# A change to a kernel

A Trainium2 kernel in raw Bass. Each change is traced through the code before it is run; then its result is given, and at the end why.

## The inputs

From the reference program:

~~~python
kernel_name = 'mk_lm_tower_d1_tok_ids1024_r4_e821d6'
~~~

The reference program's inputs, by name, type and shape:

~~~text
x: int32 [8, 512]
L0_tok_codebook: float32 [2048, 256]
L0_tok_W1: float32 [256, 1024]
L0_tok_b1: float32 [1024]
L0_tok_W2: float32 [1024, 256]
L0_tok_b2: float32 [256]
L0_attn_Wq: float32 [128, 1024]
L0_attn_Wk: float32 [128, 256]
L0_attn_Wv: float32 [128, 256]
L0_attn_Wo: float32 [1024, 256]
L0_attn_q_phase_angle: float32 [16]
L0_attn_alibi_log_slopes: float32 [16]
L0_ffn_U1: float32 [256, 64]
L0_ffn_V1: float32 [64, 1024]
L0_ffn_b1: float32 [1024]
L0_ffn_U2: float32 [1024, 64]
L0_ffn_V2: float32 [64, 256]
L0_ffn_b2: float32 [256]
~~~

## The kernel

This version passes the check below. Parts that the changes do not touch are left out, as marked.

~~~python
import concourse.bass as bass
from concourse import mybir
from contextlib import ExitStack
F32 = mybir.dt.float32
F32R = mybir.dt.float32r
I32 = mybir.dt.int32
U32 = mybir.dt.uint32
ALU = mybir.AluOpType
ACT = mybir.ActivationFunctionType
P = 128
ROWS, DIM, HID = 2048, 256, 1024
B, T = 8, 512
NT = T // P
HEADS, D, KVH = 16, 64, 4
REP = HEADS // KVH
PAIRS = HEADS // 2
RANK, FF = 64, 1024
KD = DIM // P
KH = HID // P
KF = FF // P
EPS = 1e-5
TRI = T * (NT + 1) // 2
ROW = DIM + P + KVH * D
MASKED = 1e30
LEAST_SLOPE = 1e-10
Q_AT = {3: 0, 0: 512, 2: 640, 1: 1024}
K_AT = {0: 0, 1: 512, 3: 896, 2: 1024}
Q_ORDER = (3, 2, 0, 1)
UNITS = ((3,), (2, 0), (1,))
UNIT_AT = {3: 0, 2: 0, 0: 384, 1: 0}
UNIT_OF = {3: 0, 2: 1, 0: 1, 1: 2}
UNIT_DONE = (1, 3, 4)
def lm_tower(nc, x, codebook, W1, b1, W2, b2, Wq, Wk, Wv, Wo, angle, log_slope, U1, V1, c1, U2, V2, c2, out):
    table = nc.dram_tensor("token_table", (ROWS, ROW), F32, kind="Internal").ap()
    early_rows = nc.dram_tensor("early_rows", (ROWS, DIM + P), F32, kind="Internal").ap()
    early_values = nc.dram_tensor("early_values", (ROWS, KVH * D), F32, kind="Internal").ap()
    with ExitStack() as ctx:
        def sem(name):
            return ctx.enter_context(nc.semaphore(name))
        def sb(name, shape, dt=F32):
            return ctx.enter_context(nc.sbuf_tensor(name, shape, dt))
        ident = sb("ident", [P, P])
        causal = sb("causal", [P, TRI])
        slope = sb("slope", [P, HEADS])
# ... lines 45 to 59 left out
        scratch = sb("scratch", [P, T])
        tokens = [scratch[:, t * P:(t + 1) * P] for t in range(NT)]
        vals = xn
        ps = ctx.enter_context(nc.psum_tensor("ps", [P, 8 * 512], F32))
        def bank(n):
            return ps[:, n * 512:(n + 1) * 512]
        with ExitStack() as part:
# ... lines 67 to 69 left out
def token_table(nc, part, env):
    g = env
    bank, ident, causal, slope = g["bank"], g["ident"], g["causal"], g["slope"]
    def sem(name):
        return part.enter_context(nc.semaphore(name))
    def sb(name, shape, dt=F32):
        return part.enter_context(nc.sbuf_tensor(name, shape, dt))
    CH = 512
    NC = ROWS // CH
    STEPS = NC * KH
    BEHIND, HID_RING = 2, 4
    w1_f, w2_f = sb("w1_f", [P, KD, HID]), sb("w2_f", [P, KH, DIM])
    w1_hi, w1_lo = sb("w1_hi", [P, KD, HID], F32R), sb("w1_lo", [P, KD, HID], F32R)
# ... lines 83 to 87 left out
    ang, turns_i, turns = sb("ang", [P, HEADS]), sb("turns_i", [P, HEADS], I32), sb("turns", [P, HEADS])
    sin_t, half, cos_t, inv = sb("sin_t", [P, HEADS]), sb("half", [P, HEADS]), sb("cos_t", [P, HEADS]), sb("inv", [P, HEADS])
    ls = sb("ls", [P, HEADS])
# ... lines 91 to 95 left out
    made = sb("made", [P, NT, DIM + P])
    row_stats, row_mv = sb("row_stats", [P, NT, 6]), sb("row_mv", [P, NT, 2])
    var, guess, tmp, power = (sb("row_var", [P, NT]), sb("row_guess", [P, NT]), sb("row_tmp", [P, NT]),
                              sb("row_power", [P, NT]))
    tok_hi, tok_lo, wv_hi, wv_lo, tokens, vals = (g["tok_hi"], g["tok_lo"], g["wv_hi"], g["wv_lo"], g["tokens"],
                                                  g["vals"])
    w1_in, w2_in = [sem(f"w1_in{k}") for k in range(KD)], [sem(f"w2_in{k}") for k in range(4)]
    rows_in, b_in = [sem(f"rows_in{n}") for n in range(2)], sem("b_in")
    ang_in, wq_in, rest_in, idx_in, early_in = sem("ang_in"), sem("wq_in"), sem("rest_in"), sem("idx_in"), sem("early_in")
    w1_high, w1_low, w2_high, w2_low, wv_low = (sem("w1_high"), sem("w1_low"), sem("w2_high"), sem("w2_low"),
                                                sem("wv_low"))
    ident_done, pool_step, v_step, trig_in, trig_out = (sem("ident_done"), sem("pool_step"), sem("v_step"),
                                                        sem("trig_in"), sem("trig_out"))
# ... lines 109 to 112 left out
    row_half, row_kept = sem("row_half"), sem("row_kept")
# ... lines 114 to 117 left out
    def hid_bank(n):
        return bank(n % 2)
    def ct_bank(k):
        return bank(2 + k)
    def row_bank(t):
        return bank(4 + t)[:, 0:DIM]
    def twice(t, n):
        return t.rearrange("p (n d) -> p n d", n=n).unsqueeze(2).broadcast_to([P, n, 2, D])
    flat = lambda t: t[:, :, :].rearrange("p a b -> p (a b)")
    halves = {6: (wv_hi, wv_lo, wv_f[:, :]),
              7: (g["wk_hi"][:, :, :, :], g["wk_lo"][:, :, :, :], twice(wk_f[:, :], KVH)),
              8: (g["u1_hi"][:, :, :, :], g["u1_lo"][:, :, :, :], twice(flat(u1_f), KD)),
              9: (g["v1_hi"][:, :], g["v1_lo"][:, :], v1_f[:, :]),
              10: (g["v2_hi"][:, :], g["v2_lo"][:, :], v2_f[:, :]),
              11: (g["wo_hi"][:, 0:4, :], g["wo_lo"][:, 0:4, :], wo_f[:, 0:4, :]),
              12: (g["wo_hi"][:, 4:8, :], g["wo_lo"][:, 4:8, :], wo_f[:, 4:8, :])}
    TURN_AT, VALUES_AT = 5, 7
    with nc.Block() as block:
        @block.sync
        def _(sp):
            def load_rows(i):
                if i >= 2:
                    sp.wait_ge(ct_full, KD * (i - 1))
                sp.dma_start(rows[:, i % 2, :, :], g["codebook"][i * CH:(i + 1) * CH, :].rearrange("(t p) n -> p t n", p=P))\
                    .then_inc(rows_in[i % 2], 16)
            load_rows(0)
            for k in range(KD):
                sp.dma_start(w1_f[:, k, :], g["W1"][k * P:(k + 1) * P, :]).then_inc(w1_in[k], 16)
                if k == 0:
                    sp.dma_start(b1_col[:, :], g["b1"].rearrange("(k p) -> p k", p=P), allow_slow_non_contiguous=True)\
                        .then_inc(b_in, 16)
            for k in range(4):
                sp.dma_start(w2_f[:, 2 * k:2 * k + 2, :], g["W2"][2 * k * P:(2 * k + 2) * P, :]
                             .rearrange("(k p) n -> p k n", p=P)).then_inc(w2_in[k], 16)
            sp.dma_start(b2_row[:, :], g["b2"].partition_broadcast(P)).then_inc(b_in, 16)
            for i in range(1, NC):
                load_rows(i)
            for i in range(NC):
                of_chunk = lambda t: t[i * CH:(i + 1) * CH, :].rearrange("(t p) n -> p t n", p=P)
                sp.wait_ge(pos_normed, i + 1)
                sp.dma_start(of_chunk(g["early_rows"]), made[:, :, :]).then_inc(early_in, 16)
                sp.dma_start(of_chunk(g["table"])[:, :, 0:DIM + P], made[:, :, :]).then_inc(g["left_in"], 16)
                if i < NC - 1:
                    sp.wait_ge(v_kept, 2 * i + 2)
                    sp.dma_start(of_chunk(g["early_values"]), vals[:, :, :]).then_inc(g["values_in"], 16)
                    sp.dma_start(of_chunk(g["table"])[:, :, DIM + P:ROW], vals[:, :, :]).then_inc(g["right_in"], 16)
            sp.wait_ge(idx_in, 16)
            sp.wait_ge(early_in, 16 * NC)
        @block.gpsimd
        def _(pool):
            steps = [0]
            def step(ins):
                steps[0] += 1
                ins.then_inc(pool_step, 1)
                pool.wait_ge(pool_step, steps[0])
            step(pool.memset(ident[:, :], 0.0))
            pool.affine_select(out=ident[:, :], in_=ident[:, :], compare_op=ALU.not_equal, fill=1.0, base=0,
                               pattern=[[-1, P]], channel_multiplier=1).then_inc(ident_done, 1)
            pool.dma_start(ang[:, :], g["angle"].partition_broadcast(P)).then_inc(ang_in, 16)
            pool.dma_start(ls[:, :], g["log_slope"].partition_broadcast(P)).then_inc(ang_in, 16)
            step(pool.iota(key_i, pattern=[[1, T]], base=0, channel_multiplier=0))
            for q in range(NT):
                n = P * (q + 1)
                step(pool.tensor_copy(causal[:, Q_AT[q]:Q_AT[q] + n], key_i[:, 0:n]))
                step(pool.affine_select(out=causal[:, Q_AT[q]:Q_AT[q] + n], in_=causal[:, Q_AT[q]:Q_AT[q] + n],
                                        compare_op=ALU.is_ge, fill=MASKED, base=P * q, pattern=[[-1, n]],
                                        channel_multiplier=1))
            pool.memset(power[:, :], -0.5).then_inc(half_set, 1)
            pool.wait_ge(w1_in[KD - 1], 16)
            pool.dma_start(wq_f[:, :], g["Wq"]).then_inc(wq_in, 16)
            pool.dma_start(wk_f[:, :], g["Wk"]).then_inc(rest_in, 16)
            pool.dma_start(wv_f[:, :], g["Wv"]).then_inc(rest_in, 16)
            pool.dma_start(u1_f[:, :, :], g["U1"].rearrange("(k p) n -> p k n", p=P)).then_inc(rest_in, 16)
            pool.dma_start(v1_f[0:RANK, :], g["V1"]).then_inc(rest_in, 16)
            pool.dma_start(v1_f[RANK:P, :], g["V1"]).then_inc(rest_in, 16)
            pool.dma_start(g["u2"][:, :, :], g["U2"].rearrange("(k p) n -> p k n", p=P)).then_inc(rest_in, 16)
            pool.dma_start(v2_f[0:RANK, :], g["V2"]).then_inc(rest_in, 16)
            pool.dma_start(v2_f[RANK:P, :], g["V2"]).then_inc(rest_in, 16)
            pool.dma_start(wo_f[:, :, :], g["Wo"].rearrange("(k p) n -> p k n", p=P)).then_inc(rest_in, 16)
            pool.dma_start(g["c1_col"][:, :], g["c1"].rearrange("(k p) -> p k", p=P), allow_slow_non_contiguous=True).then_inc(rest_in, 16)
            pool.dma_start(g["c2_row"][:, :], g["c2"].partition_broadcast(P)).then_inc(rest_in, 16)
            pool.dma_start(g["idx"][:, :, :], g["x"].rearrange("b (t p) -> p b t", p=P),
                           allow_slow_non_contiguous=True).then_inc(idx_in, 16)
            pool.wait_ge(half_set, 1)
            for i in range(NC):
                pool.wait_ge(var_done, i + 1)
                pool.tensor_tensor(guess[:, :], var[:, :], power[:, :], ALU.pow).then_inc(guess_done, 1)
        @block.scalar
        def _(act):
            def ct_highs(i):
                for k in range(KD):
                    act.wait_ge(ct_full, KD * i + k + 1)
                    if i >= 2:
                        act.wait_ge(hid_full, KH * (i - 1))
                    act.activation(ct_hi[:, i % 2, k, :], ct_bank(k), ACT.Copy).then_inc(ct_high, 1)
            def tok_highs(i):
                act.wait_ge(tok_full, i + 1)
                if i >= 1:
                    act.wait_ge(v_full, 2 * i)
                act.activation(tok_hi, ct_bank(0), ACT.Copy).then_inc(tok_high, 1)
            def keep_values(i):
                if i >= 1:
                    act.wait_ge(g["values_in"], 16 * i)
                    act.wait_ge(g["right_in"], 16 * i)
                for n in range(2):
                    act.wait_ge(v_full, 2 * i + n + 1)
                    act.activation(vals[:, 2 * n:2 * n + 2, :], ct_bank(1 - n).rearrange("p (t c) -> p t c", t=2),
                                   ACT.Copy).then_inc(v_kept, 1)
            ct_highs(0)
            for k in range(KD):
                act.wait_ge(w1_in[k], 16)
                act.activation(w1_hi[:, k, :], w1_f[:, k, :], ACT.Copy).then_inc(w1_high, 1)
            act.wait_ge(trig_in, 1)
            act.activation(sin_t[:, :], ang[:, :], ACT.Sin).then_inc(trig_out, 1)
            act.activation(half[:, :], ang[:, :], ACT.Sin, scale=0.5).then_inc(trig_out, 1)
            act.activation(slope[:, :], ls[:, :], ACT.Exp).then_inc(trig_out, 1)
            for n in range(STEPS):
                i, m = divmod(n, KH)
                if n < 4:
                    act.wait_ge(w2_in[n], 16)
                    act.activation(w2_hi[:, 2 * n:2 * n + 2, :], w2_f[:, 2 * n:2 * n + 2, :], ACT.Copy).then_inc(w2_high, 1)
                if n == 0:
                    act.wait_ge(b_in, 32)
                act.wait_ge(hid_full, n + 1)
                if n >= 2:
                    act.wait_ge(hid_low, n - 1)
                act.activation(hid[:, n % 2, :], hid_bank(n), ACT.Gelu_apprx_tanh, bias=b1_col[:, m:m + 1])\
                    .then_inc(hid_made, 1)
                if n >= HID_RING:
                    act.wait_ge(hid_used, n - HID_RING + 1)
                act.wait_ge(hid_made, n + 1)
                act.activation(hid_hi[:, n % HID_RING, :], hid[:, n % 2, :], ACT.Copy).then_inc(hid_high, 1)
                if m == 3 and i + 1 < NC:
                    ct_highs(i + 1)
                if i >= 1 and m == TURN_AT:
                    tok_highs(i - 1)
                if i >= 1 and m == VALUES_AT:
                    keep_values(i - 1)
                if n in halves:
                    hi, _, full = halves[n]
                    act.wait_ge(rest_in, 16 * 11)
                    act.activation(hi, full, ACT.Copy).then_inc(rest_high, 1)
        @block.vector
        def _(dve):
            steps = [0]
            def step(ins):
                steps[0] += 1
                ins.then_inc(v_step, 1)
                dve.wait_ge(v_step, steps[0])
            def ct_lows(i):
                for k in range(KD):
                    dve.wait_ge(ct_high, KD * i + k + 1)
                    dve.tensor_tensor(ct_lo[:, i % 2, k, :], ct_bank(k), ct_hi[:, i % 2, k, :].bitcast(F32), ALU.subtract)\
                        .then_inc(ct_low, 1)
            def keep_rows(i):
                for n in range(2):
                    if i >= 1:
                        dve.wait_ge(early_in, 16 * i)
                        dve.wait_ge(g["left_in"], 16 * i)
                    if n == 0:
                        dve.wait_ge(row_half, i + 1)
                    else:
                        dve.wait_ge(hid_used, KH * (i + 1))
                    both = g["ps"][:, (4 + 2 * n) * 512:(6 + 2 * n) * 512].rearrange("p (t c) -> p t c", t=2)[:, :, 0:DIM]
                    dve.tensor_tensor(made[:, 2 * n:2 * n + 2, 0:DIM], both,
                                      b2_row[:, :].unsqueeze(1).broadcast_to([P, 2, DIM]), ALU.add).then_inc(row_kept, 1)
            def norm_front(i):
                dve.wait_ge(row_kept, 2 * i + 2)
                if i >= 1:
                    dve.wait_ge(guess_done, i)
                for t in range(NT):
                    ins = dve.bn_stats(row_stats[:, t, :], made[:, t, 0:DIM])
                step(ins)
                for t in range(NT):
                    ins = dve.bn_aggr(row_mv[:, t, :], row_stats[:, t, :])
                step(ins)
                dve.tensor_scalar(var[:, :], row_mv[:, :, 1], EPS, None, ALU.add).then_inc(var_done, 1)
# ... lines 295 to 310 left out
            def tok_lows(i):
                dve.wait_ge(tok_high, i + 1)
                dve.tensor_tensor(tok_lo, ct_bank(0), tok_hi.bitcast(F32), ALU.subtract).then_inc(tok_low, 1)
            pairs = lambda t, e: t[:, :].rearrange("p (h d e) -> p h d e", h=HEADS, e=2)[:, :, :, e]
            wide = lambda t: t[:, :].unsqueeze(2).broadcast_to([P, HEADS, D // 2])
            ct_lows(0)
            dve.wait_ge(ang_in, 32)
            step(dve.tensor_scalar(turns_i[:, :], ang[:, :], 0.15915494309189535, None, ALU.mult))
            step(dve.tensor_copy(turns[:, :], turns_i[:, :]))
            for part_of_turn in (6.28125, 1.93500518798828125e-3, 3.01991598e-7):
                step(dve.scalar_tensor_tensor(ang[:, :], turns[:, :], -part_of_turn, ang[:, :], ALU.mult, ALU.add))
            dve.tensor_scalar(ang[:, :], ang[:, :], 3.1415925, -3.1415925, ALU.min, ALU.max).then_inc(trig_in, 1)
            for k in range(KD):
                dve.wait_ge(w1_high, k + 1)
                dve.tensor_tensor(w1_lo[:, k, :], w1_f[:, k, :], w1_hi[:, k, :].bitcast(F32), ALU.subtract)\
                    .then_inc(w1_low, 1)
            for n in range(STEPS):
                i, m = divmod(n, KH)
                if n < 4:
# ... lines 330 to 336 left out
                dve.tensor_tensor(hid_lo[:, n % HID_RING, :], hid[:, n % 2, :], hid_hi[:, n % HID_RING, :].bitcast(F32),
                                  ALU.subtract).then_inc(hid_low, 1)
                if i >= 1 and m == BEHIND - 1:
                    keep_rows(i - 1)
# ... lines 341 to 385 left out
        def _(pe):
            def turn_rows(i):
                pe.wait_ge(rows_in[i % 2], 16 * (i // 2 + 1))
                if i >= 1:
                    pe.wait_ge(ct_low, KD * i)
                if i >= 3:
                    pe.wait_ge(v_kept, 2 * (i - 2))
                for k in range(KD):
                    for t in range(NT):
                        mm = pe.transpose(ct_bank(k)[:, t * P:(t + 1) * P], rows[:, i % 2, t, k * P:(k + 1) * P], ident[:, :])
                    mm.then_inc(ct_full, 1)
            def first_product(n):
                i, m = divmod(n, KH)
                if m == 0:
                    pe.wait_ge(ct_low, KD * (i + 1))
                if n >= 2:
                    pe.wait_ge(hid_made, n - 1)
                cols = slice(m * P, (m + 1) * P)
                for k in range(KD):
                    if n == 0:
                        pe.wait_ge(w1_low, k + 1)
                    pe.matmul(hid_bank(n), w1_hi[:, k, cols], ct_hi[:, i % 2, k, :], start=k == 0, stop=False)
                    pe.matmul(hid_bank(n), w1_lo[:, k, cols], ct_hi[:, i % 2, k, :], start=False, stop=False)
                    mm = pe.matmul(hid_bank(n), w1_hi[:, k, cols], ct_lo[:, i % 2, k, :], start=False, stop=k == KD - 1)
                mm.then_inc(hid_full, 1)
            def second_product(n):
# ... lines 412 to 415 left out
                for t in range(NT):
                    if m == 0 and i >= 1:
                        pe.wait_ge(row_kept, 2 * (i - 1) + t // 2 + 1)
                    at = slice(t * P, (t + 1) * P)
                    hi, lo = hid_hi[:, n % HID_RING, at], hid_lo[:, n % HID_RING, at]
# ... lines 421 to 426 left out
            def turn_tokens(i):
                pe.wait_ge(tok_normed, i + 1)
                pe.wait_ge(ct_low, KD * min(i + 3, NC))
                for t in range(NT):
                    mm = pe.transpose(ct_bank(0)[:, t * P:(t + 1) * P], tokens[t], ident[:, :])
                mm.then_inc(tok_full, 1)
            def make_values(i):
                pe.wait_ge(tok_low, i + 1)
                pe.wait_ge(wv_low, 1)
                for t in range(NT):
                    dst = ct_bank(1 - t // 2)[:, t % 2 * DIM:(t % 2 + 1) * DIM]
                    at = slice(t * P, (t + 1) * P)
                    pe.matmul(dst, tok_hi[:, at], wv_hi, start=True, stop=False)
                    pe.matmul(dst, tok_lo[:, at], wv_hi, start=False, stop=False)
                    mm = pe.matmul(dst, tok_hi[:, at], wv_lo, start=False, stop=True)
                    if t % 2 == 1:
                        mm.then_inc(v_full, 1)
# ... lines 444 to 456 left out
ALL = B * HEADS
SLOTS = ALL + HEADS
O_RING = 10
FF_RING = 4
LAG = 2
P_RING = LAG + 1
def first(s):
    i, j = divmod(s, HEADS)
    out = []
    if s % 2 == 0 and s // 2 + 1 < ALL // 2:
        out.append(("q", s // 2 + 1, 0))
    if s % 4 == 1 and (s + 3) // 4 < ALL // REP:
        out.append(("k", (s + 3) // 4, 0))
    if i + 1 < B and j == 7:
        out.append(("x", i + 1, 0))
    return out
def second(s):
    i, j = divmod(s, HEADS)
    out = []
    if i >= 1:
        b = i - 1
        if b < B - 1 and 1 + LAG <= j < 1 + LAG + NT:
            out.append(("w", b, j - 1 - LAG))
        if s == ALL + 1 + LAG:
            out += [("w", b, 0), ("w", b, 1)]
        if j == 8 + LAG:
            out += [("y", b, 0), ("y", b, 1)]
        if j == 9 + LAG:
            out.append(("u", b, 0))
        if j == 10 + LAG:
            out += [("f", b, 0), ("f", b, 1), ("f", b, 2), ("f", b, 3), ("g", b, 0), ("g", b, 1), ("f", b, 4), ("f", b, 5),
                    ("g", b, 2), ("g", b, 3), ("f", b, 6), ("f", b, 7)] + [("g", b, m) for m in range(4, KF)]
        if j == 13 + LAG:
            out += [("d", b, 0), ("d", b, 1)]
    return out
def two_banks():
    out = []
    for s in range(SLOTS):
        out += [("s", s, j) for j in range(len(UNITS))] * (s < ALL)
        out += [use for use in second(s) if use[0] == "f"]
        out += [("W", B - 1, m) for m in range(2)] * (s == ALL - 1)
    return out
RING = two_banks()
RING_NO = {use: n for n, use in enumerate(RING)}
def layer(nc, part, env):
    g = env
    ident, causal, slope, bank, idx = g["ident"], g["causal"], g["slope"], g["bank"], g["idx"]
    def sem(name):
        return part.enter_context(nc.semaphore(name))
    def sb(name, shape, dt=F32):
        return part.enter_context(nc.sbuf_tensor(name, shape, dt))
# ... lines 508 to 521 left out
    turned_sb = sb("turned_sb", [P, 2, TRI])
    o_hi, o_lo = sb("o_hi", [P, O_RING, T], F32R), sb("o_lo", [P, O_RING, T], F32R)
    rank_both = sb("rank_both", [P, T], F32R)
    ff = sb("ff", [P, FF_RING, T])
    z_hi, z_lo = y_hi[:, 0, :], y_lo[:, 0, :]
    turn_ps = g["ps"][:, 2 * 512:2 * 512 + TRI]
    o_bank, a_bank, c_bank = bank(5), bank(6), bank(7)
    y_bank = (c_bank, a_bank)
    start, rows_in, stored = sem("start"), sem("rows_in"), sem("stored")
    first_values_in = sem("first_values_in")
    tok_full, tok_high, tok_low, last_full, last_kept = (sem("last_tok_full"), sem("last_tok_high"), sem("last_tok_low"),
                                                         sem("last_full"), sem("last_kept"))
    v_step = sem("v_step")
# ... lines 535 to 550 left out
    every = [("k", 0, 0)] + [use for s in range(SLOTS) for use in first(s) + second(s)]
    def a_of(*use):
        return home.get(use, a_bank)
    before = {}
# ... lines 555 to 563 left out
    def d_bank(n, m):
        return a_bank if n == B - 1 and m == 1 else c_bank
    def last_w(m):
        return bank(RING_NO["W", B - 1, m] % 2)
# ... lines 568 to 570 left out
    def value_bank(n):
        return bank(3 - n)
    with nc.Block() as block:
        @block.sync
        def _(sp):
            sp.wait_ge(last_kept, 2)
            sp.dma_start(g["early_values"][last, :].rearrange("(t p) n -> p t n", p=P), vals[:, :, :])\
                .then_inc(g["values_in"], 16)
            sp.dma_start(g["table"][last, DIM + P:ROW].rearrange("(t p) n -> p t n", p=P), vals[:, :, :])\
                .then_inc(g["right_in"], 16)
            for b in range(B - 1):
                sp.wait_ge(d_added, 2 * b + 2)
                sp.dma_start(g["out"][b:b + 1, :, :].rearrange("a (t p) n -> p (a t) n", p=P), h[:, b % 3, :, :])\
                    .then_inc(stored, 16)
            for n in range(2):
                sp.wait_ge(d_added, 2 * (B - 1) + n + 1)
                sp.dma_start(g["out"][B - 1:B, 2 * n * P:(2 * n + 2) * P, :].rearrange("a (t p) n -> p (a t) n", p=P),
                             h[:, (B - 1) % 3, 2 * n:2 * n + 2, :]).then_inc(stored, 16)
            sp.wait_ge(stored, 16 * (B + 1))
        @block.gpsimd
        def _(pool):
            def gather(b):
                if b >= 3:
                    pool.wait_ge(stored, 16 * (b - 2))
                if b == 1:
                    pool.wait_ge(g["left_in"], 16 * ROWS // T)
                    pool.wait_ge(g["right_in"], 16 * ROWS // T)
                for t in range(NT):
                    pool.indirect_dma_start(out=token_rows[:, b % 3, t, :], out_offset=None, in_=g["table"],
                                            in_offset=bass.IndirectOffsetOnAxis(ap=idx[:, b, t:t + 1].bitcast(U32), axis=0),
                                            bounds_check=ROWS - 1).then_inc(rows_in, 16)
            def root(name):
                pool.wait_ge(var_done, norm_no[name])
                pool.tensor_tensor(guess[:, :], var[:, :], minus_half[:, :], ALU.pow).then_inc(guess_done, 1)
            def normalize(s):
                pool.wait_ge(recip_done, s + 1)
                for q in Q_ORDER:
                    at = probs[:, s % P_RING, Q_AT[q]:Q_AT[q] + P * (q + 1)]
                    ins = pool.tensor_scalar(at, at, recip[:, s % P_RING, q:q + 1], None, ALU.mult)
                ins.then_inc(normed, 1)
            def gather_first(columns, src, signal):
                for t in range(NT):
                    pool.indirect_dma_start(out=token_rows[:, 0, t, columns], out_offset=None, in_=src,
                                            in_offset=bass.IndirectOffsetOnAxis(ap=idx[:, 0, t:t + 1].bitcast(U32), axis=0),
                                            bounds_check=ROWS - 1).then_inc(signal, 16)
            pool.memset(minus_half[:, :], -0.5).then_inc(start, 1)
            gather_first(slice(0, DIM + P), g["early_rows"], rows_in)
            pool.wait_ge(g["values_in"], 16 * ROWS // T)
            gather_first(slice(DIM + P, ROW), g["early_values"], first_values_in)
            pool.wait_ge(start, 1)
            for s in range(SLOTS):
                i, j = divmod(s, HEADS)
                if 1 <= s <= ALL:
                    normalize(s - 1)
                if i + 1 < B and j == 1:
                    gather(i + 1)
                if i >= 1 and j == 5 + LAG:
                    root(("y", i - 1))
                if i >= 1 and j == 8 + LAG:
                    b = i - 1
                    pool.wait_ge(xn_done, norm_no["y", b])
                    pool.tensor_tensor(h[:, b % 3, :, :], h[:, b % 3, :, :],
                                       g["c2_row"][:, :].unsqueeze(1).broadcast_to([P, NT, DIM]), ALU.add)\
                        .then_inc(c2_added, 1)
        @block.scalar
        def _(act):
            def exps(s, m):
                q = Q_ORDER[m]
                act.wait_ge(biased, NT * s + m + 1)
                at = probs[:, s % P_RING, Q_AT[q]:Q_AT[q] + P * (q + 1)]
                act.activation(at, at, ACT.Exp, bias=least[:, s % P_RING, q:q + 1], scale=-1.0,
                               accum_out=sums[:, s % P_RING, q:q + 1]).then_inc(exped, 1)
            def move(s):
                act.wait_ge(turned, s + 1)
                if s >= 2:
                    act.wait_ge(valued, s - 1)
                act.activation(turned_sb[:, s % 2, :], turn_ps, ACT.Copy).then_inc(moved, 1)
            def high(kind, n, m):
                if kind == "q":
# ... lines 650 to 656 left out
                if kind == "k":
                    act.wait_ge(k_full, n + 1)
                    if n >= 2:
                        act.wait_ge(scored, len(UNITS) * REP * (n - 1))
                    act.activation(k_hi[:, n % 2, :], a_bank, ACT.Copy).then_inc(k_high, 1)
                if kind == "x":
                    act.wait_ge(x_full, n + 1)
                    act.activation(pos_hi[:, n % 2, :], a_of("x", n, m), ACT.Copy).then_inc(x_high, 1)
                if kind == "y":
                    act.wait_ge(y_full, KD * n + m + 1)
                    if m == 0 and n >= 1:
                        act.wait_ge(d_full, 2 * n)
                    act.activation(y_hi[:, m, :], y_bank[m], ACT.Copy).then_inc(y_high, 1)
                if kind == "u":
                    act.wait_ge(u_full, n + 1)
                    act.activation(rank_both[:, :], c_bank, ACT.Copy).then_inc(u_high, 1)
                if kind == "f":
                    e = KF * n + m
# ... lines 675 to 679 left out
                if kind == "g" and m == KF - 1:
                    act.wait_ge(ff_used, KF * (n + 1))
                    act.activation(z_hi, c_bank, ACT.Copy).then_inc(z_high, 1)
            def o_part(p):
                act.wait_ge(valued, 2 * p + 2)
                if p >= O_RING:
                    act.wait_ge(w_full, NT * ((p - O_RING) // PAIRS + 1))
                act.activation(o_hi[:, p % O_RING, :], o_bank, ACT.Copy).then_inc(o_high, 1)
            act.wait_ge(tok_full, 1)
            act.activation(tok_hi, bank(2), ACT.Copy).then_inc(tok_high, 1)
            for n in range(2):
                act.wait_ge(last_full, n + 1)
# ... lines 692 to 710 left out
        def _(dve):
            done = [0]
            def step(ins):
                done[0] += 1
                ins.then_inc(v_step, 1)
            def stepped():
                dve.wait_ge(v_step, done[0])
            def norm_front(name):
                src = h[:, name[1] % 3, :, :]
                dve.wait_ge(h_added, NT * (name[1] + 1))
                for t in range(NT):
                    ins = dve.bn_stats(stats[:, t, :], src[:, t, :])
                step(ins)
                stepped()
                for t in range(NT):
                    ins = dve.bn_aggr(mv[:, t, :], stats[:, t, :])
                step(ins)
                stepped()
                dve.tensor_scalar(var[:, :], mv[:, :, 1], EPS, None, ALU.add).then_inc(var_done, 1)
# ... lines 730 to 746 left out
            def least_of(s, m):
                q = Q_ORDER[m]
                at = slice(Q_AT[q], Q_AT[q] + P * (q + 1))
                unit = RING_NO["s", s, UNIT_OF[q]]
                if s >= P_RING:
                    dve.wait_ge(turned, s - P_RING + 1)
                dve.wait_ge(scored, len(UNITS) * s + UNIT_OF[q] + 1)
                dve.tensor_tensor_reduce(out=probs[:, s % P_RING, at],
                                         in0=bank(unit % 2)[:, UNIT_AT[q]:UNIT_AT[q] + P * (q + 1)],
                                         in1=causal[:, at], scale=slope[:, s % HEADS:s % HEADS + 1], scalar=3e38,
                                         op0=ALU.add, op1=ALU.min, accum_out=least[:, s % P_RING, q:q + 1]).then_inc(biased, 1)
            def invert(s):
                dve.wait_ge(exped, NT * (s + 1))
                step(dve.tensor_scalar(recip[:, s % P_RING, :], sums[:, s % P_RING, :], 1.0, None, ALU.add))
                stepped()
                dve.reciprocal(recip[:, s % P_RING, :], recip[:, s % P_RING, :]).then_inc(recip_done, 1)
            def low(kind, n, m):
                if kind == "q":
                    for e in range(2):
                        s = 2 * n + e
                        at, to = slice(e * D, (e + 1) * D), slice((1 - e) * D, (2 - e) * D)
                        dve.wait_ge(q_high, s + 1)
                        dve.tensor_tensor(q_both[to, s % 4, :], a_of("q", n, 0)[at, :], q_both[at, s % 4, :].bitcast(F32),
                                          ALU.subtract).then_inc(q_low, 1)
                if kind == "k":
                    dve.wait_ge(k_high, n + 1)
                    dve.tensor_tensor(k_lo[:, n % 2, :], a_bank, k_hi[:, n % 2, :].bitcast(F32), ALU.subtract)\
                        .then_inc(k_low, 1)
                if kind == "x":
                    dve.wait_ge(x_high, n + 1)
                    dve.tensor_tensor(pos_lo[:, n % 2, :], a_of("x", n, m), pos_hi[:, n % 2, :].bitcast(F32), ALU.subtract)\
                        .then_inc(x_low, 1)
                if kind == "w" and n == B - 1:
                    dve.wait_ge(w_full, NT * n + 2 * m + 2)
                    two = h[:, n % 3, 2 * m:2 * m + 2, :]
                    dve.tensor_tensor(two, last_w(m).rearrange("p (t n) -> p t n", t=2), two, ALU.add).then_inc(h_added, 2)
                elif kind == "w":
                    dve.wait_ge(w_full, NT * n + m + 1)
                    dve.tensor_tensor(h[:, n % 3, m, :], c_bank[:, 0:DIM], h[:, n % 3, m, :], ALU.add).then_inc(h_added, 1)
                if kind == "y":
                    dve.wait_ge(y_high, KD * n + m + 1)
                    dve.tensor_tensor(y_lo[:, m, :], y_bank[m], y_hi[:, m, :].bitcast(F32), ALU.subtract).then_inc(y_low, 1)
                if kind == "u":
                    dve.wait_ge(u_high, n + 1)
                    dve.tensor_tensor(rank_both[D:P, :], c_bank[D:P, :], rank_both[D:P, :].bitcast(F32), ALU.subtract)\
                        .then_inc(u_low, 1)
                if kind == "g" and m == KF - 1:
                    dve.wait_ge(z_high, n + 1)
                    dve.tensor_tensor(z_lo, c_bank, z_hi.bitcast(F32), ALU.subtract).then_inc(z_low, 1)
                if kind == "d":
                    dve.wait_ge(c2_added, n + 1)
                    dve.wait_ge(d_full, 2 * n + m + 1)
                    two = h[:, n % 3, 2 * m:2 * m + 2, :]
                    dve.tensor_tensor(two, d_bank(n, m).rearrange("p (t n) -> p t n", t=2), two, ALU.add).then_inc(d_added, 1)
            def o_rest(p):
                dve.wait_ge(o_high, p + 1)
                dve.tensor_tensor(o_lo[:, p % O_RING, :], o_bank, o_hi[:, p % O_RING, :].bitcast(F32), ALU.subtract)\
                    .then_inc(o_low, 1)
            dve.wait_ge(start, 1)
            dve.wait_ge(tok_high, 1)
            dve.tensor_tensor(tok_lo, bank(2), tok_hi.bitcast(F32), ALU.subtract).then_inc(tok_low, 1)
            for use in opening:
                low(*use)
            for s in range(SLOTS):
# ... lines 811 to 814 left out
                    least_of(s, 0)
                    least_of(s, 1)
                    least_of(s, 2)
                for use in first(s):
                    low(*use)
                if s < ALL:
                    least_of(s, 3)
                if (s - LAG) % 2 == 0 and 2 + LAG <= s <= ALL + LAG:
                    o_rest((s - 2 - LAG) // 2)
                for use in second(s):
                    low(*use)
                if i >= 1 and j == 5 + LAG:
                    norm_front(("y", i - 1))
                if i >= 1 and j == 7 + LAG:
                    norm_back(("y", i - 1))
        @block.tensor
        def _(pe):
            def opened(use):
                if use in before:
                    kind, n, m = before[use]
                    over, count = emptied[kind](n, m)
                    pe.wait_ge(over, count)
            def ring_opened(use):
                if RING_NO[use] >= 2:
                    kind, n, m = RING[RING_NO[use] - 2]
                    if kind == "s":
                        pe.wait_ge(biased, NT * n + UNIT_DONE[m])
                    elif kind == "W":
                        pe.wait_ge(h_added, NT * n + 2 * m + 2)
                    else:
                        pe.wait_ge(ff_made, KF * n + m + 1)
            def three(dst, pairs):
                parts = [x for (wh, wl), (xh, xl) in pairs for x in ((wh, xh), (wl, xh), (wh, xl))]
                for n, (w, x) in enumerate(parts):
                    mm = pe.matmul(dst, w, x, start=n == 0, stop=n == len(parts) - 1)
                return mm
            def both(w, n):
                return w[:, n, :, :].rearrange("p a d -> p (a d)")
            def turn_rows(dst, src):
                for t in range(NT):
                    mm = pe.transpose(dst[:, t * P:(t + 1) * P], src[:, t, :], ident[:, :])
                return mm
            def last_products(t, pairs):
                tok = slice(t * P, (t + 1) * P)
                dst = last_w(t // 2)[:, (t % 2) * DIM:(t % 2 + 1) * DIM]
                for e in pairs:
                    slot = (PAIRS * (B - 1) + e) % O_RING
                    pe.matmul(dst, o_hi[:, slot, tok], g["wo_hi"][:, e, :], start=e == 0 and t % 2 == 0, stop=False,
                              skip_group_check=True)
                    pe.matmul(dst, o_lo[:, slot, tok], g["wo_hi"][:, e, :], start=False, stop=False, skip_group_check=True)
                    mm = pe.matmul(dst, o_hi[:, slot, tok], g["wo_lo"][:, e, :], start=False, stop=e == PAIRS - 1,
                                   skip_group_check=True)
                return mm
            def last_ahead(t):
                if t % 2 == 0:
                    ring_opened(("W", B - 1, t // 2))
                pe.wait_ge(o_low, PAIRS * B - 2)
                last_products(t, range(PAIRS - 2))
            def product(kind, n, m):
# ... lines 874 to 886 left out
                    three(a_bank, [((both(g["wk_hi"], c), both(g["wk_lo"], c)), (pos_hi[:, b % 2, :], pos_lo[:, b % 2, :]))])\
                        .then_inc(k_full, 1)
                if kind == "x":
                    pe.wait_ge(rows_in, 16 * NT * (n + 1))
                    turn_rows(a_of("x", n, m), pos[:, n % 3, :, :]).then_inc(x_full, 1)
                if kind == "w" and n == B - 1:
                    pe.wait_ge(o_low, PAIRS * (n + 1))
# ... lines 894 to 904 left out
                if kind == "u":
                    pe.wait_ge(y_low, KD * (n + 1))
                    three(c_bank, [((both(g["u1_hi"], k), both(g["u1_lo"], k)), (y_hi[:, k, :], y_lo[:, k, :]))
                                   for k in range(KD)]).then_inc(u_full, 1)
                if kind == "f":
                    pe.wait_ge(u_low, n + 1)
                    cols = slice(m * P, (m + 1) * P)
                    dst = bank(RING_NO[kind, n, m] % 2)
                    pe.matmul(dst, g["v1_hi"][:, cols], rank_both[:, :], start=True, stop=False)
                    pe.matmul(dst, g["v1_lo"][:, cols], rank_both[:, :], start=False, stop=True).then_inc(ff_full, 1)
                if kind == "g":
                    e = KF * n + m
# ... lines 917 to 940 left out
            def turn(s):
                pe.wait_ge(normed, s + 1)
                if s >= 1:
                    pe.wait_ge(moved, s)
                else:
                    pe.wait_ge(last_kept, 2)
                for k in range(NT):
                    for q in range(k, NT):
                        mm = pe.transpose(turn_ps[:, K_AT[k] + P * (q - k):K_AT[k] + P * (q - k + 1)],
                                          probs[:, s % P_RING, Q_AT[q] + P * k:Q_AT[q] + P * (k + 1)], ident[:, :])
                mm.then_inc(turned, 1)
            def values(s):
                b, n = divmod(s, HEADS)
                if s == 0:
                    pe.wait_ge(first_values_in, 16 * NT)
                elif n == 0:
                    pe.wait_ge(rows_in, 16 * NT * (b + 1))
                if s >= 2:
                    pe.wait_ge(o_low, s // 2)
                pe.wait_ge(moved, s + 2)
# ... lines 961 to 1001 left out
_INS = ["x", "L0_tok_codebook", "L0_tok_W1", "L0_tok_b1", "L0_tok_W2", "L0_tok_b2", "L0_attn_Wq", "L0_attn_Wk",
        "L0_attn_Wv", "L0_attn_Wo", "L0_attn_q_phase_angle", "L0_attn_alibi_log_slopes", "L0_ffn_U1", "L0_ffn_V1",
        "L0_ffn_b1", "L0_ffn_U2", "L0_ffn_V2", "L0_ffn_b2"]
_OUT = ((B, T, DIM), "float32")
def kernel(**inputs):
# ... lines 1007 to 1012 left out
    for name in _INS:
        a = _np.ascontiguousarray(inputs[name])
        arrays[f"in_{name}_dram"] = a
        args.append(nc.dram_tensor(f"in_{name}_dram", a.shape, _mybir.dt.from_np(a.dtype), kind="ExternalInput").ap())
    shape, dtype = _OUT
    args.append(nc.dram_tensor("out_dram", shape, _mybir.dt.from_np(_np.dtype(dtype)), kind="ExternalOutput").ap())
# ... lines 1019 to 1022 left out
~~~

## The check

Each version is built for the chip and then run in the instruction-level simulator with its race detector on. The run must end, and the outputs must be finite and agree with the reference within bounds. A version can fail by a data race, a semaphore race, a deadlock, NaN or inf, wrong values, a read of memory that it has not written, or a refusal by the build. The simulator fills memory that was never written with NaN and refuses most reads of bytes that still belong to an earlier tile.

## Change 1, to the kernel above

~~~diff
--- before.py
+++ after.py
@@ -60,6 +60,7 @@
         scratch = sb("scratch", [P, T])
         tokens = [scratch[:, t * P:(t + 1) * P] for t in range(NT)]
         vals = xn
+        spare = sb("spare", [P, 1])
         ps = ctx.enter_context(nc.psum_tensor("ps", [P, 8 * 512], F32))
         def bank(n):
             return ps[:, n * 512:(n + 1) * 512]
@@ -99,7 +100,7 @@
                               sb("row_power", [P, NT]))
     tok_hi, tok_lo, wv_hi, wv_lo, tokens, vals = (g["tok_hi"], g["tok_lo"], g["wv_hi"], g["wv_lo"], g["tokens"],
                                                   g["vals"])
-    w1_in, w2_in = [sem(f"w1_in{k}") for k in range(KD)], [sem(f"w2_in{k}") for k in range(4)]
+    w1_in, w2_in = [sem(f"w1_in{k}") for k in range(2 * KD)], [sem(f"w2_in{k}") for k in range(4)]
     rows_in, b_in = [sem(f"rows_in{n}") for n in range(2)], sem("b_in")
     ang_in, wq_in, rest_in, idx_in, early_in = sem("ang_in"), sem("wq_in"), sem("rest_in"), sem("idx_in"), sem("early_in")
     w1_high, w1_low, w2_high, w2_low, wv_low = (sem("w1_high"), sem("w1_low"), sem("w2_high"), sem("w2_low"),
@@ -123,6 +124,8 @@
         return bank(4 + t)[:, 0:DIM]
     def twice(t, n):
         return t.rearrange("p (n d) -> p n d", n=n).unsqueeze(2).broadcast_to([P, n, 2, D])
+    def w1_part(n):
+        return n % KD, slice(n // KD * HID // 2, (n // KD + 1) * HID // 2)
     flat = lambda t: t[:, :, :].rearrange("p a b -> p (a b)")
     halves = {6: (wv_hi, wv_lo, wv_f[:, :]),
               7: (g["wk_hi"][:, :, :, :], g["wk_lo"][:, :, :, :], twice(wk_f[:, :], KVH)),
@@ -131,7 +134,7 @@
               10: (g["v2_hi"][:, :], g["v2_lo"][:, :], v2_f[:, :]),
               11: (g["wo_hi"][:, 0:4, :], g["wo_lo"][:, 0:4, :], wo_f[:, 0:4, :]),
               12: (g["wo_hi"][:, 4:8, :], g["wo_lo"][:, 4:8, :], wo_f[:, 4:8, :])}
-    TURN_AT, VALUES_AT = 5, 7
+    TURN_AT, VALUES_AT = 6, 7
     with nc.Block() as block:
         @block.sync
         def _(sp):
@@ -141,9 +144,10 @@
                 sp.dma_start(rows[:, i % 2, :, :], g["codebook"][i * CH:(i + 1) * CH, :].rearrange("(t p) n -> p t n", p=P))\
                     .then_inc(rows_in[i % 2], 16)
             load_rows(0)
-            for k in range(KD):
-                sp.dma_start(w1_f[:, k, :], g["W1"][k * P:(k + 1) * P, :]).then_inc(w1_in[k], 16)
-                if k == 0:
+            for n in range(2 * KD):
+                k, cols = w1_part(n)
+                sp.dma_start(w1_f[:, k, cols], g["W1"][k * P:(k + 1) * P, cols]).then_inc(w1_in[n], 16)
+                if n == 1:
                     sp.dma_start(b1_col[:, :], g["b1"].rearrange("(k p) -> p k", p=P), allow_slow_non_contiguous=True)\
                         .then_inc(b_in, 16)
             for k in range(4):
@@ -154,15 +158,17 @@
                 load_rows(i)
             for i in range(NC):
                 of_chunk = lambda t: t[i * CH:(i + 1) * CH, :].rearrange("(t p) n -> p t n", p=P)
+                sp.wait_ge(row_kept, 2 * i + 2)
+                sp.dma_start(of_chunk(g["early_rows"])[:, :, 0:DIM], made[:, :, 0:DIM]).then_inc(early_in, 16)
                 sp.wait_ge(pos_normed, i + 1)
-                sp.dma_start(of_chunk(g["early_rows"]), made[:, :, :]).then_inc(early_in, 16)
+                sp.dma_start(of_chunk(g["early_rows"])[:, :, DIM:DIM + P], made[:, :, DIM:DIM + P]).then_inc(early_in, 16)
                 sp.dma_start(of_chunk(g["table"])[:, :, 0:DIM + P], made[:, :, :]).then_inc(g["left_in"], 16)
                 if i < NC - 1:
                     sp.wait_ge(v_kept, 2 * i + 2)
                     sp.dma_start(of_chunk(g["early_values"]), vals[:, :, :]).then_inc(g["values_in"], 16)
                     sp.dma_start(of_chunk(g["table"])[:, :, DIM + P:ROW], vals[:, :, :]).then_inc(g["right_in"], 16)
             sp.wait_ge(idx_in, 16)
-            sp.wait_ge(early_in, 16 * NC)
+            sp.wait_ge(early_in, 32 * NC)
         @block.gpsimd
         def _(pool):
             steps = [0]
@@ -183,7 +189,7 @@
                                         compare_op=ALU.is_ge, fill=MASKED, base=P * q, pattern=[[-1, n]],
                                         channel_multiplier=1))
             pool.memset(power[:, :], -0.5).then_inc(half_set, 1)
-            pool.wait_ge(w1_in[KD - 1], 16)
+            pool.wait_ge(w1_in[2 * KD - 1], 16)
             pool.dma_start(wq_f[:, :], g["Wq"]).then_inc(wq_in, 16)
             pool.dma_start(wk_f[:, :], g["Wk"]).then_inc(rest_in, 16)
             pool.dma_start(wv_f[:, :], g["Wv"]).then_inc(rest_in, 16)
@@ -224,15 +230,17 @@
                     act.activation(vals[:, 2 * n:2 * n + 2, :], ct_bank(1 - n).rearrange("p (t c) -> p t c", t=2),
                                    ACT.Copy).then_inc(v_kept, 1)
             ct_highs(0)
-            for k in range(KD):
-                act.wait_ge(w1_in[k], 16)
-                act.activation(w1_hi[:, k, :], w1_f[:, k, :], ACT.Copy).then_inc(w1_high, 1)
-            act.wait_ge(trig_in, 1)
-            act.activation(sin_t[:, :], ang[:, :], ACT.Sin).then_inc(trig_out, 1)
-            act.activation(half[:, :], ang[:, :], ACT.Sin, scale=0.5).then_inc(trig_out, 1)
-            act.activation(slope[:, :], ls[:, :], ACT.Exp).then_inc(trig_out, 1)
+            for n in range(2 * KD):
+                k, cols = w1_part(n)
+                act.wait_ge(w1_in[n], 16)
+                act.activation(w1_hi[:, k, cols], w1_f[:, k, cols], ACT.Copy).then_inc(w1_high, 1)
             for n in range(STEPS):
                 i, m = divmod(n, KH)
+                if n == 5:
+                    act.wait_ge(trig_in, 1)
+                    act.activation(sin_t[:, :], ang[:, :], ACT.Sin).then_inc(trig_out, 1)
+                    act.activation(half[:, :], ang[:, :], ACT.Sin, scale=0.5).then_inc(trig_out, 1)
+                    act.activation(slope[:, :], ls[:, :], ACT.Exp).then_inc(trig_out, 1)
                 if n < 4:
                     act.wait_ge(w2_in[n], 16)
                     act.activation(w2_hi[:, 2 * n:2 * n + 2, :], w2_f[:, 2 * n:2 * n + 2, :], ACT.Copy).then_inc(w2_high, 1)
@@ -272,7 +280,7 @@
             def keep_rows(i):
                 for n in range(2):
                     if i >= 1:
-                        dve.wait_ge(early_in, 16 * i)
+                        dve.wait_ge(early_in, 32 * i)
                         dve.wait_ge(g["left_in"], 16 * i)
                     if n == 0:
                         dve.wait_ge(row_half, i + 1)
@@ -314,16 +322,17 @@
             pairs = lambda t, e: t[:, :].rearrange("p (h d e) -> p h d e", h=HEADS, e=2)[:, :, :, e]
             wide = lambda t: t[:, :].unsqueeze(2).broadcast_to([P, HEADS, D // 2])
             ct_lows(0)
+            for n in range(2 * KD):
+                k, cols = w1_part(n)
+                dve.wait_ge(w1_high, n + 1)
+                dve.tensor_tensor(w1_lo[:, k, cols], w1_f[:, k, cols], w1_hi[:, k, cols].bitcast(F32), ALU.subtract)\
+                    .then_inc(w1_low, 1)
             dve.wait_ge(ang_in, 32)
             step(dve.tensor_scalar(turns_i[:, :], ang[:, :], 0.15915494309189535, None, ALU.mult))
             step(dve.tensor_copy(turns[:, :], turns_i[:, :]))
             for part_of_turn in (6.28125, 1.93500518798828125e-3, 3.01991598e-7):
                 step(dve.scalar_tensor_tensor(ang[:, :], turns[:, :], -part_of_turn, ang[:, :], ALU.mult, ALU.add))
             dve.tensor_scalar(ang[:, :], ang[:, :], 3.1415925, -3.1415925, ALU.min, ALU.max).then_inc(trig_in, 1)
-            for k in range(KD):
-                dve.wait_ge(w1_high, k + 1)
-                dve.tensor_tensor(w1_lo[:, k, :], w1_f[:, k, :], w1_hi[:, k, :].bitcast(F32), ALU.subtract)\
-                    .then_inc(w1_low, 1)
             for n in range(STEPS):
                 i, m = divmod(n, KH)
                 if n < 4:
@@ -402,8 +411,8 @@
                     pe.wait_ge(hid_made, n - 1)
                 cols = slice(m * P, (m + 1) * P)
                 for k in range(KD):
-                    if n == 0:
-                        pe.wait_ge(w1_low, k + 1)
+                    if n == 0 or n == KH // 2:
+                        pe.wait_ge(w1_low, n // (KH // 2) * KD + k + 1)
                     pe.matmul(hid_bank(n), w1_hi[:, k, cols], ct_hi[:, i % 2, k, :], start=k == 0, stop=False)
                     pe.matmul(hid_bank(n), w1_lo[:, k, cols], ct_hi[:, i % 2, k, :], start=False, stop=False)
                     mm = pe.matmul(hid_bank(n), w1_hi[:, k, cols], ct_lo[:, i % 2, k, :], start=False, stop=k == KD - 1)
@@ -460,19 +469,23 @@
 FF_RING = 4
 LAG = 2
 P_RING = LAG + 1
-def first(s):
-    i, j = divmod(s, HEADS)
+EARLY = 2
+def queries_and_keys(s):
     out = []
     if s % 2 == 0 and s // 2 + 1 < ALL // 2:
         out.append(("q", s // 2 + 1, 0))
     if s % 4 == 1 and (s + 3) // 4 < ALL // REP:
         out.append(("k", (s + 3) // 4, 0))
+    return out
+def first(s):
+    i, j = divmod(s, HEADS)
+    out = [] if s < EARLY else queries_and_keys(s)
     if i + 1 < B and j == 7:
         out.append(("x", i + 1, 0))
     return out
 def second(s):
     i, j = divmod(s, HEADS)
-    out = []
+    out = queries_and_keys(s) if s < EARLY else []
     if i >= 1:
         b = i - 1
         if b < B - 1 and 1 + LAG <= j < 1 + LAG + NT:
@@ -522,13 +535,14 @@
     turned_sb = sb("turned_sb", [P, 2, TRI])
     o_hi, o_lo = sb("o_hi", [P, O_RING, T], F32R), sb("o_lo", [P, O_RING, T], F32R)
     rank_both = sb("rank_both", [P, T], F32R)
+    spare = g["spare"]
     ff = sb("ff", [P, FF_RING, T])
     z_hi, z_lo = y_hi[:, 0, :], y_lo[:, 0, :]
     turn_ps = g["ps"][:, 2 * 512:2 * 512 + TRI]
     o_bank, a_bank, c_bank = bank(5), bank(6), bank(7)
     y_bank = (c_bank, a_bank)
     start, rows_in, stored = sem("start"), sem("rows_in"), sem("stored")
-    first_values_in = sem("first_values_in")
+    first_rows_in, first_values_in = sem("first_rows_in"), sem("first_values_in")
     tok_full, tok_high, tok_low, last_full, last_kept = (sem("last_tok_full"), sem("last_tok_high"), sem("last_tok_low"),
                                                          sem("last_full"), sem("last_kept"))
     v_step = sem("v_step")
@@ -614,15 +628,16 @@
                                             in_offset=bass.IndirectOffsetOnAxis(ap=idx[:, 0, t:t + 1].bitcast(U32), axis=0),
                                             bounds_check=ROWS - 1).then_inc(signal, 16)
             pool.memset(minus_half[:, :], -0.5).then_inc(start, 1)
-            gather_first(slice(0, DIM + P), g["early_rows"], rows_in)
+            gather_first(slice(0, DIM + P), g["early_rows"], first_rows_in)
             pool.wait_ge(g["values_in"], 16 * ROWS // T)
             gather_first(slice(DIM + P, ROW), g["early_values"], first_values_in)
+            gather(1)
             pool.wait_ge(start, 1)
             for s in range(SLOTS):
                 i, j = divmod(s, HEADS)
                 if 1 <= s <= ALL:
                     normalize(s - 1)
-                if i + 1 < B and j == 1:
+                if i >= 1 and i + 1 < B and j == 1:
                     gather(i + 1)
                 if i >= 1 and j == 5 + LAG:
                     root(("y", i - 1))
@@ -685,6 +700,7 @@
                 if p >= O_RING:
                     act.wait_ge(w_full, NT * ((p - O_RING) // PAIRS + 1))
                 act.activation(o_hi[:, p % O_RING, :], o_bank, ACT.Copy).then_inc(o_high, 1)
+            act.activation(spare[:, :], ident[:, 0:1], ACT.Exp)
             act.wait_ge(tok_full, 1)
             act.activation(tok_hi, bank(2), ACT.Copy).then_inc(tok_high, 1)
             for n in range(2):
@@ -815,6 +831,9 @@
                     least_of(s, 0)
                     least_of(s, 1)
                     least_of(s, 2)
+                if 1 <= s <= EARLY:
+                    for use in queries_and_keys(s - 1):
+                        low(*use)
                 for use in first(s):
                     low(*use)
                 if s < ALL:
@@ -822,7 +841,8 @@
                 if (s - LAG) % 2 == 0 and 2 + LAG <= s <= ALL + LAG:
                     o_rest((s - 2 - LAG) // 2)
                 for use in second(s):
-                    low(*use)
+                    if s >= EARLY:
+                        low(*use)
                 if i >= 1 and j == 5 + LAG:
                     norm_front(("y", i - 1))
                 if i >= 1 and j == 7 + LAG:
@@ -887,7 +907,10 @@
                     three(a_bank, [((both(g["wk_hi"], c), both(g["wk_lo"], c)), (pos_hi[:, b % 2, :], pos_lo[:, b % 2, :]))])\
                         .then_inc(k_full, 1)
                 if kind == "x":
-                    pe.wait_ge(rows_in, 16 * NT * (n + 1))
+                    if n == 0:
+                        pe.wait_ge(first_rows_in, 16 * NT)
+                    else:
+                        pe.wait_ge(rows_in, 16 * NT * n)
                     turn_rows(a_of("x", n, m), pos[:, n % 3, :, :]).then_inc(x_full, 1)
                 if kind == "w" and n == B - 1:
                     pe.wait_ge(o_low, PAIRS * (n + 1))
@@ -954,7 +977,7 @@
                 if s == 0:
                     pe.wait_ge(first_values_in, 16 * NT)
                 elif n == 0:
-                    pe.wait_ge(rows_in, 16 * NT * (b + 1))
+                    pe.wait_ge(rows_in, 16 * NT * b)
                 if s >= 2:
                     pe.wait_ge(o_low, s // 2)
                 pe.wait_ge(moved, s + 2)
~~~

### Trace

1. The diff, in order.
- `spare` [P,1] is added to the outer scope.
- `w1_in` grows to 4 semaphores; `w1_part` gives four W1 pieces; `TURN_AT` goes 5 to 6.
- W1 loads, highs and lows run per piece; pool waits `w1_in[3]`.
- SP splits the `early_rows` store in two, the first after `row_kept`; `early_in` waits become `32 * NC` and `32 * i`.
- ACT's trig block moves to step n == 5; DVE's trig reduction moves behind the W1 lows.
- PE waits `w1_low` at n = 0 and n = 4.
- `queries_and_keys` puts q and k of slots 0 and 1 into `second`; DVE does their lows one slot later.
- `first_rows_in` is split off `rows_in`; `gather(1)` moves before the loop; `rows_in` targets drop by one batch.
- A dummy Exp writes `spare`.

2. W1 pieces. KD = 2, HID = 1024. n = 0,1 gives k = 0,1 with columns 0:512; n = 2,3 gives k = 0,1 with 512:1024. Four pieces cover `w1_f`. Is any matmul ahead of its piece? Steps m = 0..3 use columns 0:512. At n = 0 PE waits `w1_low` 1 and 2. At n = 4, `4 // 4 * 2 + k + 1` is 3 and 4, and m = 4 starts at column 512. Later chunks follow on the same PE stream. Each low waits `w1_high` n+1, so the highs are covered too. Pool's `w1_in[3]` exists, has a single DMA and reaches 16.

3. Trig block. DVE raises `trig_in` after `ang_in` 32 and before its step loop. Can ACT reach n = 5? At n = 4 ACT needs `hid_low` 3 and `hid_used` 1, which come from DVE steps 0 to 2 and PE's second product 0. That holds unless DVE waits for `trig_out` in its first three steps. The `trig_out` wait lies in left-out lines, so its position is not shown. A DVE wait at step 3 or later would be satisfied, since ACT's step 5 places the trig work ahead of its own hid waits. ACT's earlier steps read neither `sin_t` nor `slope`. `slope` is read in the next block.

4. `TURN_AT` 6. ACT handles tokens at m = 6 and values at m = 7. Could `ct_bank(0)` be overwritten early? `turn_tokens(i)` waits `ct_low` of chunk min(i+3, NC) - 1, whose highs run at m == 3. `make_values` waits `tok_low` i+1 before writing bank 2 again, and that low waits `tok_high`. Turning at 6 still comes before values at 7 on ACT. The PE and DVE call sites are left out, though they share the constant's scope.

5. Early store. Trip i = 0: SP waits `row_kept` 2, both halves of `made[:, :, 0:DIM]`, then stores 256 columns. After `pos_normed` 1 it stores columns 256:384 and the left table. The two stores hit disjoint DRAM columns. Does anything rewrite `made` columns 0:256 meanwhile? `keep_rows(1)` does, after `early_in` 32 and `left_in` 16. Could `early_in` 32 be met by a mixture? The first store of chunk 1 needs `row_kept` 4, which follows both halves of `keep_rows(1)`, so at the wait only chunk 0's two stores can contribute, 16 each. Middle trip i = 2 wants 64, with the same argument. At the end 32 * 4 = 128 equals eight stores of 16. Norm-back's body is left out; the norm front only reads these columns.

6. Does SP's new wait stall a producer? All `load_rows` are issued before this loop. `row_kept` comes from DVE, and for chunk i it waits only for stores of chunk i-1. No cycle follows. The last left-table store's lifetime is bounded as earlier: the wait following it still covers only `early_in`, and `gather(1)` itself waits `left_in` 64 before writing `token_rows`. The new 4-byte outer tensor shifts both parts alike, so it creates no new relative overlap.

7. Gather counts. `gather_first` of rows makes `first_rows_in` 64, and `product("x", 0)` waits 64. `gather(1)` makes `rows_in` 64; x 1 at s = 7 waits 64; gather(2) at s = 17 makes 128; x 2 at s = 23 waits 128. Last: gather(7) at s = 97 makes 448; x 7 at s = 103 waits 448, and `values(112)` waits 16 * 4 * 7 = 448. The `i >= 1` guard prevents a second gather(1).
Can gather(2)'s increments meet x 1's wait for 64? Pool issues gather(2) after `normalize(16)`, which needs `recip_done` 17, hence scores of slot 16, which PE issues after x 1. `values(16)` repeats a threshold PE has already passed.

8. `gather(1)` at its new place writes slot 1, whereas batch 0 uses slot 0. It reads `table` after `left_in` 64 and `right_in` 64, all four chunks. Is `right_in` reachable before Pool normalizes anything? SP raises it after `last_kept` 2, which rests on the opening's token and value work; the printed ACT, DVE and SP parts of that chain wait on nothing from Pool except `start`, which is incremented by the earlier memset. Pool already waits `values_in` 64 from the same SP branch. The pages' rule that a DMA reader must wait for the completion semaphore is met: the Trainium skill's DMA page says the full increment means the data landed.

9. Early q and k. second(0) = q 1; second(1) = k 1; first(2) = q 2. `every` concatenates first(s) + second(s), so the order of uses stays q 1, k 1, q 2. DVE: s = 1 lows q 1 after `least_of(1, 2)`; s = 2 lows k 1, then first(2)'s q 2. The `s >= EARLY` guard stops duplicates in slots 0 and 1. Together the lows still run once each.
Is there a cycle? DVE at s = 1 needs scores of slot 1 (pair 0, opening's q) and then `q_high` from ACT's slot 0. k 1's product may wait for q 1's lows; those need nothing from k 1. Scores of slot 2 need q 1, whose lows follow slot 1's scores. k 1 serves slots 4 to 7, so it is not needed at slot 2. The PE and ACT loop bodies are left out; with second(s) behind slot s+1's scores or ahead of it, the chain stays acyclic.

10. Dummy Exp. `ident[:, 0:1]` was written in the earlier block; ACT may read SBUF and write `spare` in SBUF. No other instruction uses `spare`, and it has its own storage. `g["spare"]` depends on how the env is built, which is left out. Outer growth is 4 bytes of payload per partition; three more semaphores are opened in all.

11. Weighing. The riskiest new access is `gather(1)` writing slot 1 and counting on `rows_in` ahead of the loop; its source is closed by `pool.wait_ge(g["right_in"], 16 * ROWS // T)` with the `left_in` wait, and its count by `pe.wait_ge(rows_in, 16 * NT * n)`. The remaining doubt is the unseen position of the `trig_out` wait and the PE loop order. No printed line gives a fault, so the forecast is that the version passes.

Verdict before the run: it passes the check (chance of passing: 84 in 100).

### Result

The version passed the check. It also gave the right result on a Trainium2 chip.

## Why change 1 passed

A near version failed with a semaphore race:

~~~text
SemaphoreRace: Pool (I-1606) increments semaphore 151:rows_in from 64 to 80 and is not ordered after PE (I-7552)'s wait for it >= 64, which can be met by Pool (I-1579) (incremented it to 16), Pool (I-1582) (incremented it to 32), Pool (I-1585) (incremented it to 48), Pool (I-1588) (incremented it to 64) and also by Pool (I-1582) (incremented it to 32), Pool (I-1585) (incremented it to 48), Pool (I-1588) (incremented it to 64) and this update: on hardware the wait may pass after either.
~~~

From that version to this one:

~~~diff
--- before.py
+++ after.py
@@ -543,5 +543,5 @@
     y_bank = (c_bank, a_bank)
     start, rows_in, stored = sem("start"), sem("rows_in"), sem("stored")
-    first_values_in = sem("first_values_in")
+    first_rows_in, first_values_in = sem("first_rows_in"), sem("first_values_in")
     tok_full, tok_high, tok_low, last_full, last_kept = (sem("last_tok_full"), sem("last_tok_high"), sem("last_tok_low"),
                                                          sem("last_full"), sem("last_kept"))
@@ -629,5 +629,5 @@
                                             bounds_check=ROWS - 1).then_inc(signal, 16)
             pool.memset(minus_half[:, :], -0.5).then_inc(start, 1)
-            gather_first(slice(0, DIM + P), g["early_rows"], rows_in)
+            gather_first(slice(0, DIM + P), g["early_rows"], first_rows_in)
             pool.wait_ge(g["values_in"], 16 * ROWS // T)
             gather_first(slice(DIM + P, ROW), g["early_values"], first_values_in)
@@ -908,5 +908,8 @@
                         .then_inc(k_full, 1)
                 if kind == "x":
-                    pe.wait_ge(rows_in, 16 * NT * (n + 1))
+                    if n == 0:
+                        pe.wait_ge(first_rows_in, 16 * NT)
+                    else:
+                        pe.wait_ge(rows_in, 16 * NT * n)
                     turn_rows(a_of("x", n, m), pos[:, n % 3, :, :]).then_inc(x_full, 1)
                 if kind == "w" and n == B - 1:
@@ -975,5 +978,5 @@
                     pe.wait_ge(first_values_in, 16 * NT)
                 elif n == 0:
-                    pe.wait_ge(rows_in, 16 * NT * (b + 1))
+                    pe.wait_ge(rows_in, 16 * NT * b)
                 if s >= 2:
                     pe.wait_ge(o_low, s // 2)
~~~

The easiest place to break was moving `gather(1)` ahead of Pool's slot loop. Batch 0's row gather and `gather(1)` can then be in flight together, with no Pool wait on the completion of the first.

In the near version both incremented `rows_in`, and PE waited for 64. The message says this wait can be met by I-1579, I-1582, I-1585 and I-1588, or by the last three and I-1606. I-1606 is likely `gather(1)`'s first DMA, and the wait is likely the one for x 0. PE could then transpose batch 0's rows before one token tile had landed.

The rule comes from the message: a later increment not ordered after a wait must not be able to help meet it. The Trainium skill's DMA page gives the same hazard for DMAs in flight that share a semaphore.

Here `gather_first(slice(0, DIM + P), g["early_rows"], first_rows_in)` has its own count, and x 0 waits `first_rows_in` for 64. `gather(1)` alone takes `rows_in` to 64, so x n and `values` wait for 64 times the batch number. `gather(2)` stays at s = 17 behind `normalize(16)`, which likely follows x 1's wait.

The kernel before the change shared `rows_in` safely because `gather(1)` stood behind `normalize(0)`, whose probabilities depend on x 0.

The trace in hindsight. The forecast was right. Step 7 decided it: it recounted 64 for `first_rows_in`, 64, 128 and 448 for `rows_in`, and ordered `gather(2)` behind x 1. It never stated that a shared count would let `gather(1)` meet x 0's wait, and step 11 credits only the `rows_in` wait, not the separate semaphore.

Step 6 is false in "for chunk i it waits only for stores of chunk i-1": `keep_rows(i)` also waits `row_half` for i + 1 and `hid_used` for 8 * (i + 1), and chunk 0 waits for no store.

Steps 3, 4, 7, 8, 9 and 10 rested partly on left-out lines. The check and the chip run settle that the `trig_out` placement, PE and ACT slot order and `g["spare"]` caused no failure.

To carry over. When a DMA gather is issued earlier, check whether its increments can now meet a wait meant for an earlier gather on the same semaphore. If the semaphore is split, recount every remaining wait target and check that the next gather is still ordered behind the last wait it could help meet, or behind the increments which that wait counts.
